# A change to a kernel

A Trainium2 kernel in raw Bass. Each change is traced through the code before it is run; then its result is given, and at the end why.

## The inputs

The reference program's inputs, by name, type and shape:

~~~text
x: float32 [6250, 256]
src: int32 [100000]
dst: int32 [100000]
edge_type_8: int32 [100000]
node_type_4: int32 [6250]
L0_gnn_k_linears: float32 [4, 256, 256]
L0_gnn_q_linears: float32 [4, 256, 256]
L0_gnn_v_linears: float32 [4, 256, 256]
L0_gnn_a_linears: float32 [4, 256, 256]
L0_gnn_relation_att: float32 [8, 4, 64, 64]
L0_gnn_relation_msg: float32 [8, 4, 64, 64]
L0_gnn_relation_pri: float32 [8, 4]
L0_gnn_skip: float32 [4]
L0_mix_Wq: float32 [256, 256]
L0_mix_Wk: float32 [256, 256]
L0_mix_Wv: float32 [256, 256]
L0_mix_Wm: float32 [256, 256]
L0_mix_W1: float32 [512, 512]
L0_mix_W2: float32 [512, 256]
L0_mix_g1: float32 [256]
L0_mix_b1: float32 [256]
L0_mix_g2: float32 [256]
L0_mix_b2: float32 [256]
L0_ffn_attention_mask: float32 [8, 1, 1, 512]
L0_ffn_wr: float32 [256, 1]
L0_ffn_br: float32 [1]
L0_ffn_w1: float32 [256, 1024]
L0_ffn_b1: float32 [1024]
L0_ffn_w2: float32 [1024, 256]
L0_ffn_b2: float32 [256]
~~~

## The kernel

This version passes the check below. Parts that the changes do not touch are left out, as marked.

~~~python
import numpy as np
import concourse.bass as bass
from concourse import mybir
f32, i32, i16, bf16 = mybir.dt.float32, mybir.dt.int32, mybir.dt.int16, mybir.dt.bfloat16
ALU = mybir.AluOpType
ACT = mybir.ActivationFunctionType
AX = mybir.AxisListType
PEENG, DVEENG, POOLENG, SPENG = mybir.EngineType.PE, mybir.EngineType.DVE, mybir.EngineType.Pool, mybir.EngineType.SP
P = 128
N, E, C = 6250, 100000, 256
NT = -(-N // P)
NP = NT * P
LAST = N - (NT - 1) * P
GT = 4
NG = -(-NT // GT)
CC = C // P
H, DK = 4, 64
# ... lines 18 to 24 stand in the diff
HALF = CH // P
NCH = E // CH + (1 if E % CH else 0) + NT - 1
GC = 8
SG = -(-NCH // GC)
NPAIR = SG * GC // 2
PG = GC // 2
ROWS = GC * HALF
SLOTS = ROWS + 2
WEIGH_LAG, SUM_LAG, ADD_LAG = 5, 6, 7
# ... lines 34 to 39 left out
LN_EPS, ATT_EPS = 1e-5, 1e-6
# ... lines 41 to 43 left out
KT = -(-KK // P)
KLAST = KK - (KT - 1) * P
KG = -(-KT // GT)
AW = C + H
HM = 32
HC = P // HM
# ... lines 50 to 55 left out
NR, NRB, NQ3, NFR = 16, 3, 3, 3
# ... lines 57 to 59 left out
ACC_PARTS = 7
EX0 = C - H
# ... lines 62 to 65 left out
class Psum:
    def __init__(self, nc):
        self.bank = [nc.alloc_psum_tensor(f"bank{i}", [P, 512], f32) for i in range(8)]
        self.full = [nc.alloc_semaphore(f"bank{i}_full") for i in range(8)]
        self.empty = [nc.alloc_semaphore(f"bank{i}_empty") for i in range(8)]
        self.fillings, self.turn, self.named = [0] * 8, {}, {}
    def take(self, ring, *name):
        self.turn[ring] = (self.turn.get(ring, -1) + 1) % len(ring)
        b = ring[self.turn[ring]]
        self.fillings[b] += 1
        self.named[name] = (b, self.fillings[b])
        return b, self.fillings[b]
    def at(self, *name):
        return self.named[name]
    def note(self, name):
        self.named[(name,)] = list(self.fillings)
class DmaRing:
    def __init__(self, nc, name, n, parts=1, sems=None, begun=0):
        self.sems, self.parts, self.begun = sems or [nc.alloc_semaphore(f"{name}{i}") for i in range(n)], parts, begun
    def sem(self, i):
        return self.sems[i % len(self.sems)]
    def done(self, i):
        return self.begun + 16 * self.parts * (i // len(self.sems) + 1)
def sort_edges(nc, d_dst, d_row, d_sorted, d_place, d_total, room, iota_row, iota_p, unsorted):
# ... lines 90 to 93 left out
    work, dma = nc.alloc_semaphore("sort_work"), nc.alloc_semaphore("sort_dma")
    lo = 0
    def part(*shape, dt=None):
# ... lines 97 to 102 left out
    before, same = part(P), part(2, P)
# ... lines 104 to 107 left out
    def step(ins):
        ins.then_inc(work, 1)
        G.wait_ge(work, 1)
        G.sem_clear(work)
# ... lines 112 to 156 left out
        step(G.tensor_tensor(out=moved, in0=moved, in1=a[:, NF - 1:NF], op=ALU.add))
        move(lambda: G.dma_start(d_total[:, :], moved),
             lambda: G.dma_start(other, d_total.rearrange("(o e) u -> o (e u)", o=1).to_broadcast([P, P])))
        step(G.tensor_tensor(out=other, in0=other, in1=before, op=ALU.mult))
# ... lines 161 to 170 left out
def build(nc, x, src, dst, etype, ntype, kW, qW, vW, aW, att, msg, pri, skip, mWq, mWk, mWv, mWm,
          mW1, mW2, g1, b1, g2, b2, wr, br, fw1, fb1, fw2, fb2, out):
    V, A, G, TE, S = nc.vector, nc.scalar, nc.gpsimd, nc.tensor, nc.sync
# ... lines 174 to 191 left out
    at = [0]
    def room(n):
        lo = at[0]
# ... lines 195 to 197 left out
    def view(lo, n, pat=None, dt=None, **kw):
        ap = arena[:, lo:lo + n]
        if dt is not None:
            ap = ap.bitcast(dt)
        return ap.rearrange(pat, **kw) if pat else ap
# ... lines 203 to 208 left out
    KVX = view(room(CC * (P + HC)), CC * (P + HC), "p (c n) -> p c n", c=CC)
# ... lines 210 to 217 left out
        lo = sm[0]
# ... lines 219 to 223 left out
    mv = tiny(GT * 2).rearrange("p (t s) -> p t s", s=2)
    var, rstd, nt_tmp, shift = tiny(GT), tiny(GT), tiny(GT), tiny(GT)
    g1T, b1T = tiny(CC), tiny(CC)
# ... lines 227 to 241 left out
    scale = [tiny(H) for _ in range(2)]
# ... lines 243 to 246 left out
    lo = lo_S + 3072
# ... lines 248 to 260 left out
    lo = lo_N
# ... lines 262 to 273 left out
    lo = lo_S
# ... lines 275 to 277 left out
    is_t, before, colsum, colend = (view(lo + i * T * NT, T * NT, "p (t j) -> p t j", t=T) for i in range(4)); lo += 4 * T * NT
# ... lines 279 to 290 left out
    lo = lo_E
# ... lines 292 to 300 left out
    lo = lo_E
# ... lines 302 to 306 left out
    brk = view(lo, CG * HALF * 3 * P // 2, "p (g j k e) -> p g j k e", dt=bf16, g=CG, j=HALF, k=3); lo += CG * HALF * 3 * P // 2
    linkP = view(lo, 3 * CG * HALF, "p (k g j) -> p k g j", k=3, g=CG); lo += 3 * CG * HALF
    first_bf, first_f = view(lo, SG, dt=bf16)[0:1, 0:SG], view(lo + SG, SG)[0:1, :]; lo += 2 * SG
    assert lo <= lo_E + E_SIZE
    lo = lo_R
    MW = MT * P
    y2 = view(lo, MT * C, "p (t n) -> p t n", t=MT); lo += MT * C
# ... lines 314 to 320 stand in the diff
    prod = view(lo, 2 * HALF * C); lo += 2 * HALF * C
    lo_ring = lo
    ring = view(lo, NR * HALF * KV, "p (c j n) -> p c j n", c=NR, j=HALF); lo += NR * HALF * KV
    lo = max(lo, lo_slots_end)
    WQ = view(lo, CC * C, "p (c n) -> p c n", c=CC); lo += CC * C
    WM = view(lo, CC * C, "p (c n) -> p c n", c=CC); lo += CC * C
# ... lines 327 to 329 left out
    xTs = [view(lo + i * CC * MW, CC * MW, "p (c n) -> p c n", c=CC) for i in range(2)]; lo += 2 * CC * MW
    base = view(lo, MT * C, "p (t n) -> p t n", t=MT); lo += MT * C
    relB = [view(lo + i * CH, CH, dt=bf16) for i in range(NRB)]; lo += NRB * CH
    oh = [view(lo + i * CH, CH, dt=bf16) for i in range(2)]; lo += 2 * CH
# ... lines 334 to 342 left out
    q3r = [view(lo + i * 2 * 3 * C // 2, 2 * 3 * C // 2, "p (c s n) -> p c s n", dt=bf16, c=2, s=3) for i in range(NQ3)]; lo += NQ3 * 3 * C
    assert lo <= ARENA, lo
    lo = lo_R
# ... lines 346 to 365 left out
    ntr2 = [view(lo + i * 512, 512, dt=i32) for i in range(2)]; lo += 1024
# ... lines 367 to 369 left out
    pk = [view(lo + i * GT * 2 * C, GT * 2 * C, "p (t n) -> p t n", t=GT) for i in range(2)]; lo += 2 * GT * 2 * C
    yb = [view(lo + i * C, C) for i in range(NY)]; lo += NY * C
    assert lo <= ARENA, lo
# ... lines 373 to 379 stand in the diff
        return nc.alloc_semaphore(name)
    numbers, consts, cleared, blocks_cleared, nt_float, types_split = sem("numbers"), sem("consts"), sem("cleared"), sem("blocks_cleared"), sem("nt_float"), sem("types_split")
# ... lines 382 to 387 left out
    oh_made, scored, dve_step, targets_made, weighed = sem("oh_made"), sem("scored"), sem("dve_step"), sem("targets_made"), sem("weighed")
# ... lines 389 to 392 left out
    mix_cleared, k_elu, kx_summed, kx_copied, kvx_ready, q_elu, norm_ready, y2_normed, mix_base = (
        sem("mix_cleared"), sem("k_elu"), sem("kx_summed"), sem("kx_copied"), sem("kvx_ready"), sem("q_elu"), sem("norm_ready"), sem("y2_normed"), sem("mix_base"))
# ... lines 395 to 402 left out
    mixw_in, mbase_in, mbase_out = sem("mixw_in"), DmaRing(nc, "mbase_in", 1), DmaRing(nc, "mbase_out", 1)
# ... lines 404 to 408 left out
    relB_in, q3_in = DmaRing(nc, "relB_in", NRB), DmaRing(nc, "q3_in", NQ3, 2)
    brk_in, xTs_in = DmaRing(nc, "brk_in", NFR, 2), DmaRing(nc, "xTs_in", 2)
# ... lines 411 to 422 left out
    def x_loaded(g):
        return x_in.done(g) + (16 if g == NG - 1 else 0)
    def mtiles(g):
        return list(range(g * MT, min(NT, (g + 1) * MT)))
    def picked_in(g):
# ... lines 428 to 433 stand in the diff
        return d[g * MW:g * MW + len(mtiles(g)) * P, :].rearrange("(t p) n -> p t n", p=P)
    def last_of(g):
        return (g + 1) * PG - 1
    def tensor_program():
        def transpose(dst_ps, src_ap):
            return TE.transpose(dst_ps, src_ap, ident)
        def types():
            TE.wait_ge(consts, 3)
            TE.wait_ge(nt_float, 1)
            b, k = psum.take(PRO, "nt")
            TE.transpose(bank[b][:, 0:NT], ntN, ident[0:NT, 0:NT]).then_inc(full[b], 1)
            TE.wait_ge(types_split, 1)
            b, k = psum.take(PRO, "before")
# ... lines 447 to 478 left out
        def sum_keys(g):
            TE.wait_ge(mix_cleared, 1)
            for h, tiles in enumerate(halves_of(g)):
                TE.wait_ge(k_elu, 2 * g + h + 1)
                for tile in tiles:
                    i, rows = tile % GT, P if tile < NT - 1 else LAST
# ... lines 485 to 535 left out
        def typed(s):
# ... lines 537 to 540 left out
            if s % 8 == 0:
                _, w_at = nc.values_load_multi_w_load_instructions(
# ... lines 543 to 562 left out
        def table_rows(s, m):
# ... lines 564 to 570 left out
            for h2, (b, k) in enumerate(both):
                half = slice(h2 * DK, (h2 + 1) * DK)
# ... lines 573 to 592 left out
        def nodes():
            TE.wait_ge(kx_copied, CC)
            turn_x(0)
            for s in range(-1, NTS):
# ... lines 597 to 606 left out
                if s == 0:
                    TE.wait_ge(slots_known, 2)
                    TE.wait_ge(msg_in, 16 * 4)
                    for c in range(CC):
                        for r0 in range(0, R, 4):
                            ba, ka = psum.at("att", c, r0)
                            TE.wait_ge(empty[ba], ka)
# ... lines 614 to 618 left out
                if s == SUMS_SLOT:
                    turn_sums()
# ... lines 621 to 735 stand in the diff
                TE.wait_ge(ex_put, g)
                TE.wait_ge(scale_made, g)
            transpose(bank[GB][0:H * ROWS, 0:P], Sg[g % 2].rearrange("p h c j -> p (h c j)")).then_inc(rows_turned, 1)
        def turn_ends(g):
            TE.wait_ge(tops_made, g + 1)
            to, rows = bank[GB], top_row[g % 2]
            for lo_, col in ((C_A, rows[:, 0:1]), (C_L, rows[:, P - 1:P])):
                ins = TE.matmul(to[0:1, lo_:lo_ + H * SLOTS].rearrange("p (h s) -> p h s", h=H)[:, :, 1:1 + ROWS], lhsT=col,
                                rhs=ident[0:H * ROWS, 0:H * ROWS].rearrange("p (h r) -> p h r", h=H), start=True, stop=True, is_transpose=True)
            ins.then_inc(ends_turned, 1)
        def turn_carry(g):
            TE.wait_ge(chained, g + 1)
            TE.matmul(bank[GB][:, C_F:C_F + H], lhsT=ones[0:1, :], rhs=f_arg[g % 2], start=True, stop=True)
# ... lines 749 to 751 left out
        def turn_weights(g):
            TE.wait_ge(ex_rows, g + 1)
            TE.transpose(bank[GB][:, C_EX:C_EX + H * ROWS], ex_row[g % 2], ident[0:H * ROWS, 0:H * ROWS]).then_inc(ex_turned, 1)
# ... lines 755 to 760 left out
        work = mix()
        for b in range(8):
            TE.wait_ge(empty[b], psum.at("tables")[b])
# ... lines 764 to 777 stand in the diff
                turn_weights(g - 1)
            next(work, None)
        for _ in work:
            pass
        TE.wait_ge(ex_put, SG)
        TE.wait_ge(scale_made, SG)
        def split_types(tile):
            g, i4 = divmod(tile, GT)
            TE.wait_ge(averaged, g + 1)
            b, k = psum.take(ALL, "ag", tile)
# ... lines 788 to 822 left out
        for part in range(2):
# ... lines 824 to 868 left out
    def scalar_program():
        def norms(g):
# ... lines 871 to 876 left out
            for i in range(n):
                A.activation(xns[g % NXN][:, i, 0:C], xs[g % NX][:, i, :], ACT.Identity, bias=sh[:, i:i + 1],
                             scale=sh[:, GT + i:GT + i + 1]).then_inc(xn_ready, 1)
            A.wait_ge(xn_ready, through(g))
            for i in range(n):
                A.activation(xs[g % NX][:, i, :], xs[g % NX][:, i, :], ACT.Identity, bias=sh[:, i:i + 1],
                             scale=sh[:, 2 * GT + i:2 * GT + i + 1]).then_inc(base_made, 1)
# ... lines 884 to 930 left out
        def table_rows(s, m):
            if m == 0:
                if s == 0:
                    A.wait_ge(xT_out, 16 * NG)
                if s >= NTAB:
                    A.wait_ge(tab_out.sem(s - NTAB), tab_out.done(s - NTAB))
            for h2 in range(2 if m == 3 else 1):
                b, k = psum.at("tab", s, m, h2)
                A.wait_ge(full[b], k)
                A.copy(tabs[s % NTAB][:, :, m * P + h2 * DK:m * P + (h2 + 1) * DK], bank[b][:, :].rearrange("p (r n) -> p r n", r=R)).then_inc(empty[b], 1)
        def turn_sums():
            b, k = psum.at("kxT")
            A.wait_ge(full[b], k)
            A.copy(KXT, bank[b][:, :].rearrange("p (i n) -> p i n", i=CC)).then_inc(empty[b], 1)
        for g in range(NX, NG - 1):
            A.wait_ge(base_out.sem(g), base_out.done(g))
        turn_x(0)
        for s in range(-1, NTS):
# ... lines 949 to 958 left out
                table_rows(s, 2)
                table_rows(s, 3)
# ... lines 961 to 978 stand in the diff
                    A.wait_ge(full[b], k)
                    if g:
                        bh, kh = psum.at("ap", g - 1, len(mtiles(g - 1)) - 1)
                        A.wait_ge(full[bh], kh)
# ... lines 983 to 1000 stand in the diff
                    A.wait_ge(full[bf], kf)
                    b, k = psum.at("wm", g)
# ... lines 1003 to 1036 stand in the diff
            A.wait_ge(ex_turned, g + 1)
            A.wait_ge(scored, last_of(g) + 1)
            lo_ = g * GC % NR
            A.copy(ring[:, lo_:lo_ + GC, :, EX0:C].rearrange("p c j h -> p (c j) h"),
                   bank[GB][:, C_EX:C_EX + H * ROWS].rearrange("p (h r) -> p r h", h=H)).then_inc(ex_put, 1)
# ... lines 1042 to 1055 stand in the diff
            lo_, hi_ = NT * AW * i // ACC_PARTS, NT * AW * (i + 1) // ACC_PARTS
            A.activation(acc[:, lo_:hi_], ones[:, 0:1].to_broadcast([P, hi_ - lo_]), ACT.Copy, scale=0.0).then_inc(acc_cleared, 1)
# ... lines 1058 to 1071 stand in the diff
            b, k = psum.at("ag", tile)
            A.wait_ge(full[b], k)
            if tile >= NMA:
                bm, km = psum.at("a", tile - NMA)
                A.wait_ge(full[bm], km)
            A.copy(aT[tile % NMA], bank[b][:, 0:C].rearrange("p (c n) -> p c n", c=CC)).then_inc(empty[b], 1)
        def finish_group(g):
# ... lines 1079 to 1081 left out
            if g >= 2:
                A.wait_ge(pair_out.sem(g - 2), pair_out.done(g - 2))
                A.wait_ge(weights_done, g - 1)
            for i4 in range(n):
                A.activation(pair[s][:, i4, 0:C], x1[g % NX1][:, i4, :], ACT.Identity, bias=shift[:, i4:i4 + 1],
                             scale=rstd[:, i4:i4 + 1]).then_inc(xl_ready, 1)
# ... lines 1088 to 1102 left out
        for _ in finishing:
# ... lines 1104 to 1129 left out
    def vector_program():
        n_step = 0
        def step(ins):
            nonlocal n_step
            ins.then_inc(dve_step, 1)
            n_step += 1
            return n_step
        def rsqrt(v, y, tmp, t, between=iter(())):
            V.wait_ge(dve_step, t)
            t = step(V.tensor_scalar(y.bitcast(i32), v.bitcast(i32), -0.5, float(0x5F3759DF), ALU.mult, ALU.add))
            for _ in range(3):
                V.wait_ge(dve_step, t)
                t = step(V.tensor_tensor(out=tmp, in0=y, in1=y, op=ALU.mult))
                V.wait_ge(dve_step, t)
                next(between, None)
                t = step(V.scalar_tensor_tensor(out=tmp, in0=tmp, scalar=-0.5, in1=v, op0=ALU.mult, op1=ALU.mult))
                V.wait_ge(dve_step, t)
                next(between, None)
                t = step(V.scalar_tensor_tensor(out=y, in0=tmp, scalar=1.5, in1=y, op0=ALU.add, op1=ALU.mult))
            return t
# ... lines 1150 to 1463 left out
        for s in range(-1, NTS):
# ... lines 1465 to 1473 left out
            if s == FLAG_SLOT:
                b, k = psum.at("first")
                V.wait_ge(full[b], k)
                V.tensor_scalar(first_is, bank[b][:, 0:SG], iota_p, None, ALU.is_equal).then_inc(empty[b], 1)
# ... lines 1478 to 1486 left out
            if s == VALUES_SLOT:
                b, k = psum.at("kvm")
                V.wait_ge(full[b], k)
                for c in range(CC):
                    V.tensor_scalar(KVX[:, c, P:], bmask[:, ::HM], KX[:, c, C:XN1], None, ALU.mult).then_inc(kvx_ready, 1)
                for c in range(CC):
                    ins = V.scalar_tensor_tensor(out=KVX[:, c, 0:P], in0=bank[b][:, c * P:(c + 1) * P], scalar=1.0 / N, in1=bmask,
# ... lines 1494 to 1498 left out
        def row_stats(lo_, parts):
            for i, part in enumerate(parts):
                t = step(V.bn_stats(stats[:, lo_ + i, :], part))
            V.wait_ge(dve_step, t)
            for i in range(len(parts)):
# ... lines 1504 to 1530 stand in the diff
                        t = step(V.tensor_scalar(zn[:, i], both[:, :, P:], ATT_EPS, None, ALU.add))
                        V.wait_ge(dve_step, t)
                        t = step(V.reciprocal(zn[:, i], zn[:, i]))
                        V.wait_ge(dve_step, t)
                        for c in range(CC):
                            ins = V.scalar_tensor_tensor(
# ... lines 1537 to 1568 stand in the diff
        V.wait_ge(rel_out, 16)
        V.wait_ge(brk_out, 64)
        def make_oh(p):
            V.wait_ge(relB_in.sem(p), relB_in.done(p))
# ... lines 1573 to 1575 left out
            V.tensor_scalar(oh[p % 2], relB[p % NRB], iota_p, None, ALU.is_equal).then_inc(oh_made, 1)
        def product(p, i):
            c = 2 * p + i
            if i == 0:
                V.wait_ge(rows_in.sem(p), rows_in.done(p))
# ... lines 1581 to 1584 left out
            V.tensor_tensor(out=prod[:, i * HALF * C:(i + 1) * HALF * C].rearrange("p (j n) -> p j n", j=HALF),
                            in0=bank[b][:, :].rearrange("p (j n) -> p j n", j=HALF), in1=ring[:, c % NR, :, 0:C], op=ALU.mult).then_inc(empty[b], 1)
        def score(p):
# ... lines 1588 to 1590 left out
            g, at_ = divmod(p, PG)
            if at_ == 0 and g >= 2:
                V.wait_ge(rows_turned, g - 1)
            V.tensor_reduce(Sg[g % 2][:, :, 2 * at_:2 * at_ + 2, :].rearrange("p h c j -> p c j h"),
                            prod.rearrange("p (c j h d) -> p c j h d", c=2, j=HALF, h=H), AX.X, ALU.add).then_inc(scored, 1)
# ... lines 1596 to 1621 left out
        def shift_rows(g):
            V.wait_ge(carry_turned, g + 1)
            marks, rows, to = breaks[g % NFR], top_row[g % 2], bank[GB][0:H * ROWS, :]
# ... lines 1625 to 1636 left out
        def load_places(g):
            nonlocal a_at
            _, a_at = nc.values_load_multi_w_load_instructions(
                offr[0:1, NCP + g * GC:NCP + (g + 1) * GC], engines=[DVEENG], min_val=0, max_val=(NT - 1) * AW,
                skip_runtime_bounds_check_because="a chunk's tile is below the number of tiles")
        def scale_sums(g):
# ... lines 1643 to 1649 left out
            V.tensor_tensor(out=sums.rearrange("p (h d) -> p h d", h=H), in0=acc[:, H:][:, bass.ds(a_at[0], C)].rearrange("p (h d) -> p h d", h=H),
                            in1=scale[g % 2].unsqueeze(2).to_broadcast([P, H, DK]), op=ALU.mult).then_inc(acc_scaled, 1)
            V.tensor_tensor(out=den, in0=acc[:, bass.ds(a_at[0], H)], in1=scale[g % 2], op=ALU.mult).then_inc(acc_scaled, 1)
            V.wait_ge(acc_scaled, 2 * g + 2)
        def add_chunk(c):
# ... lines 1655 to 1660 left out
            V.tensor_tensor(out=o, in0=acc[:, bass.ds(a_at[c % GC], AW)], in1=bank[b][:, 0:AW], op=ALU.add).then_inc(empty[b], 1)
        a_at = None
        work = mix()
        make_oh(0)
        make_oh(1)
        for p in range(NPAIR + ADD_LAG):
            g, at_ = divmod(p, PG)
            a = p - ADD_LAG
            if a >= 0 and a % PG == 0:
                scale_sums(a // PG)
            for i in range(2):
                if a >= 0:
# ... lines 1673 to 1682 stand in the diff
                load_places((a + 1) // PG)
            if p + 2 < NPAIR:
                make_oh(p + 2)
            next(work, None)
            if WEIGH_LAG <= p < NPAIR + WEIGH_LAG:
                edge_targets(p - WEIGH_LAG)
            if at_ == 0 and 1 <= g <= SG:
                chain_rows(g - 1)
            next(work, None)
        for _ in work:
            pass
        b, k = psum.at("sum", 2 * NPAIR - 1)
        V.wait_ge(empty[b], k)
        V.wait_ge(mix_base, MG)
# ... lines 1697 to 1711 left out
        def split_types(tile):
# ... lines 1713 to 1717 left out
            if tile >= NMA:
                bm, km = psum.at("a", tile - NMA)
# ... lines 1720 to 1780 left out
        for _ in finishing:
# ... lines 1782 to 1833 left out
        step(V.scalar_tensor_tensor(out=klo, in0=klo, scalar=1.0, in1=eqm, op0=ALU.add, op1=ALU.mult))
# ... lines 1835 to 1852 left out
        V.tensor_tensor(out=selv, in0=selv, in1=eqm, op=ALU.add).then_inc(cols_ready, 1)
# ... lines 1854 to 1987 left out
    def sync_program():
# ... lines 1989 to 2073 left out
        def load_q(p):
            nonlocal q_at
            if 2 * p % GC == 0:
                _, q_at = nc.values_load_multi_w_load_instructions(
# ... lines 2078 to 2082 left out
            for c in (2 * p, 2 * p + 1):
                S.dma_start(q3r[p % NQ3][:, c % 2].rearrange("p s n -> p (s n)"), d_q3[bass.ds(q_at[c % GC], P), :]).then_inc(q3_in.sem(p), 16)
        def load_marks(g):
# ... lines 2086 to 2088 left out
            S.dma_start(breaks[g % NFR], d_brk[g * GC:(g + 1) * GC, :].rearrange("(o c) (j m) -> o (c j) m", o=1, j=HALF).to_broadcast([H, ROWS, 3 * P])).then_inc(brk_in.sem(g), 16)
            for_heads = d_link[:, g * ROWS:(g + 1) * ROWS].rearrange("(o k) r -> o k r", o=1)
            S.dma_start(links[g % NFR][:, :, :, 1:1 + ROWS], for_heads.unsqueeze(2).to_broadcast([1, 3, H, ROWS]), allow_slow_non_contiguous=True).then_inc(brk_in.sem(g), 16)
        def mix():
# ... lines 2093 to 2097 left out
            def load_xT(g):
                w = len(mtiles(g)) * P
                if g >= 2:
                    b, k = psum.at("w1", g - 2, 1)
                    S.wait_ge(full[b], k)
                S.dma_start(xTs[g % 2][:, :, 0:w], d_xT[:, :, g * MW:g * MW + w].rearrange("c p n -> p c n")).then_inc(xTs_in.sem(g), 16)
            def load_base(g):
                n = len(mtiles(g))
                if g:
                    S.wait_ge(mbase_out.sem(g - 1), mbase_out.done(g - 1))
                S.dma_start(base[:, 0:n, :], mrows_of(d_base, g)).then_inc(mbase_in.sem(g), 16)
            for g in range(2):
# ... lines 2110 to 2133 stand in the diff
        S.wait_ge(brk_out, 64)
        S.wait_ge(off_in, 16)
        S.wait_ge(links_cleared, 1)
        work = mix()
        next(work)
# ... lines 2139 to 2142 left out
        for i in range(NTS - NKQV, NTS):
            S.wait_ge(q_out.sem(i), q_out.done(i))
        for p in range(NQ3):
            load_q(p)
        for p in range(NPAIR + SUM_LAG):
            if p >= 2 and p - 2 + NRB < NPAIR:
                load_rel(p - 2 + NRB)
            if p >= 1 and p - 1 + NQ3 < NPAIR:
                load_q(p - 1 + NQ3)
# ... lines 2152 to 2159 stand in the diff
        b, k = psum.at("sum", 2 * NPAIR - 1)
        S.wait_ge(empty[b], k)
        b, k = psum.at("w2", MG - 1)
# ... lines 2163 to 2219 left out
~~~

## The check

Each version is built for the chip and then run in the instruction-level simulator with its race detector on. The run must end, and the outputs must be finite and agree with the reference within bounds. A version can fail by a data race, a semaphore race, a deadlock, NaN or inf, wrong values, a read of memory that it has not written, or a refusal by the build. The simulator fills memory that was never written with NaN and refuses most reads of bytes that still belong to an earlier tile.

## Change 1, to the kernel above

~~~diff
--- before.py
+++ after.py
@@ -18,7 +18,8 @@
 R, T = 8, 4
 MT = 2
 MG = -(-NT // MT)
-MIX_LEAD, MIX_DELAY = 4, 10
+MIX_LEAD, MIX_DELAY, MIX_PERIOD = 8, 20, 34
+AT_WQ, AT_AP, AT_M1, AT_WM, AT_M2, AT_W1, AT_W2 = (0, 1), (5, 6), 8, (11, 12), 18, (21, 22, 24, 25, 27, 28, 30, 31), (2, 4, 7, 9)
 NTS = (N + T * (P - 1)) // P
 KQV, KV = 3 * C, 2 * C
 CH = 256
@@ -314,7 +315,7 @@
     mT = view(lo, CC * MW, "p (c n) -> p c n", c=CC); lo += CC * MW
     QE = mT
     hT = view(lo, 4 * MW, "p (c n) -> p c n", c=4); lo += 4 * MW
-    QT = hT[:, 2:4, :]
+    QT = view(lo, CC * MW, "p (c n) -> p c n", c=CC); lo += CC * MW
     xh = view(lo, MT * C, "p (t n) -> p t n", t=MT); lo += MT * C
     zn = view(lo, MT * CC * HC, "p (t c h) -> p t c h", t=MT, c=CC); lo += MT * CC * HC
     so = [view(lo + i * 2 * CH, 2 * CH, "p (c j n) -> p c j n", c=2, j=HALF) for i in range(2)]; lo += 4 * CH
@@ -373,7 +374,7 @@
     psum = Psum(nc)
     bank, full, empty = psum.bank, psum.full, psum.empty
     PRO, KEYS, SLOT, TAB, ALL = (0, 1, 2), (4, 5), (0, 1, 2, 3), (4, 5, 6, 7), (0, 1, 2, 3, 4, 5, 6, 7)
-    QB, SB, GB, BG = (0, 1, 5), (2, 3), 4, (6, 7)
+    QB, SB, GB, BG, BH = (0, 1, 5), (2, 3), 4, (6,), (7,)
     KX_ACC, INV = (3, 6), 7
     C_A, C_L, C_IN, C_EX, C_F = P, P + H * SLOTS, P + 2 * H * SLOTS, P + 2 * H * SLOTS + 2, P + 2 * H * SLOTS + 2 + H * ROWS
     def sem(name):
@@ -428,6 +429,14 @@
         return pk_in.done(g) - 16 * (GT - len(picked_of(g)))
     def at_nodes(nodes, s):
         return bass.IndirectOffsetOnAxis(ap=nodes[:, s:s + 1], axis=0)
+    def quarters(first):
+        now = -first
+        def until(g, q):
+            nonlocal now
+            while now < g * MIX_PERIOD + q:
+                now += 1
+                yield
+        return until
     def rows_of(d, g):
         return d[g * 512:g * 512 + len(tiles_of(g)) * P, :].rearrange("(t p) n -> p t n", p=P)
     def mrows_of(d, g):
@@ -621,115 +630,121 @@
                 if s == VALUES_SLOT:
                     values_of_sums()
         def mix():
-            def last_product(g, i):
+            until = quarters(MIX_LEAD)
+            def last_product(g, part):
+                i, half = divmod(part, 2)
+                n = len(mtiles(g))
+                if i >= n:
+                    return
+                if part == 0:
+                    for o2 in range(2):
+                        b1_, k1_ = psum.at("w1", g, o2)
+                        TE.wait_ge(empty[b1_], k1_)
+                    b, k = psum.take(BH, "w2", g)
+                    TE.wait_ge(empty[b], k - 1)
                 b, k = psum.at("w2", g)
-                for kc in range(4):
+                for kc in (2 * half, 2 * half + 1):
                     ins = TE.matmul(bank[b][:, i * C:(i + 1) * C], lhsT=hT[:, kc, i * P:(i + 1) * P], rhs=W2[:, kc, :],
                                     start=kc == 0, stop=kc == 3)
-                if i == len(mtiles(g)) - 1:
+                if part == 2 * n - 1:
                     ins.then_inc(full[b], 1)
-            for _ in range(MIX_LEAD):
-                yield
+            yield from until(0, 0)
             TE.wait_ge(mixw_in, 16 * 7)
             for g in range(MG + 1):
-                if g and len(mtiles(g - 1)) > 1:
-                    last_product(g - 1, 1)
-                yield
+                if g < MG:
+                    n = len(mtiles(g))
+                    w = n * P
+                    TE.wait_ge(xTs_in.sem(g), xTs_in.done(g))
+                    b, k = psum.take(BG, "wq", g)
+                    TE.wait_ge(empty[b], k - 1)
+                    for c in range(CC):
+                        yield from until(g, AT_WQ[c])
+                        for kc in range(CC):
+                            ins = TE.matmul(bank[b][:, c * w:(c + 1) * w], lhsT=WQ[:, kc, c * P:(c + 1) * P], rhs=xTs[g % 2][:, kc, 0:w], start=kc == 0, stop=kc == CC - 1)
+                    ins.then_inc(full[b], 1)
+                if g:
+                    for part in range(2):
+                        yield from until(g, AT_W2[part])
+                        last_product(g - 1, part)
+                if g < MG:
+                    for i in range(n):
+                        yield from until(g, AT_AP[i])
+                        if i == 0:
+                            TE.wait_ge(q_elu, g + 1)
+                        b, k = psum.take(BG, "ap", g, i)
+                        TE.wait_ge(empty[b], k - 1)
+                        for c in range(CC):
+                            ins = TE.matmul(bank[b][:, c * (P + HC):(c + 1) * (P + HC)], lhsT=QT[:, c, i * P:(i + 1) * P], rhs=KVX[:, c, :],
+                                            start=True, stop=True)
+                        ins.then_inc(full[b], 1)
+                if g:
+                    yield from until(g, AT_W2[2])
+                    last_product(g - 1, 2)
+                if g < MG:
+                    yield from until(g, AT_M1)
+                    b, k = psum.take(BG, "m1T", g)
+                    TE.wait_ge(empty[b], k - 1)
+                    for c in range(CC):
+                        for i in range(n):
+                            ins = transpose(bank[b][:, c * w + i * P:c * w + (i + 1) * P], xh[:, i, c * P:(c + 1) * P])
+                    ins.then_inc(full[b], 1)
+                if g:
+                    yield from until(g, AT_W2[3])
+                    last_product(g - 1, 3)
                 if g == MG:
                     return
-                n = len(mtiles(g))
-                w = n * P
-                TE.wait_ge(xTs_in.sem(g), xTs_in.done(g))
-                b, k = psum.take(BG, "wq", g)
-                TE.wait_ge(empty[b], k - 1)
-                for c in range(CC):
-                    for kc in range(CC):
-                        ins = TE.matmul(bank[b][:, c * w:(c + 1) * w], lhsT=WQ[:, kc, c * P:(c + 1) * P], rhs=xTs[g % 2][:, kc, 0:w], start=kc == 0, stop=kc == CC - 1)
-                ins.then_inc(full[b], 1)
-                yield
-                yield
-                TE.wait_ge(q_elu, g + 1)
+                b, k = psum.take(BG, "wm", g)
                 for i in range(n):
-                    b, k = psum.take(BG, "ap", g, i)
+                    yield from until(g, AT_WM[i])
                     TE.wait_ge(empty[b], k - 1)
                     for c in range(CC):
-                        ins = TE.matmul(bank[b][:, c * (P + HC):(c + 1) * (P + HC)], lhsT=QT[:, c, i * P:(i + 1) * P], rhs=KVX[:, c, :],
-                                        start=True, stop=True)
-                    ins.then_inc(full[b], 1)
-                yield
-                yield
-                ba, ka = psum.at("ap", g, n - 1)
-                TE.wait_ge(empty[ba], ka)
-                b, k = psum.take(BG, "m1T", g)
+                        ins = TE.matmul(bank[b][:, i * C:(i + 1) * C], lhsT=hT[:, c, i * P:(i + 1) * P], rhs=WM[:, c, :],
+                                        start=c == 0, stop=c == CC - 1)
+                ins.then_inc(full[b], 1)
+                yield from until(g, AT_M2)
+                bw, kw = psum.at("wm", g)
+                TE.wait_ge(empty[bw], kw)
+                b, k = psum.take(BH, "m2T", g)
                 TE.wait_ge(empty[b], k - 1)
                 for c in range(CC):
                     for i in range(n):
                         ins = transpose(bank[b][:, c * w + i * P:c * w + (i + 1) * P], xh[:, i, c * P:(c + 1) * P])
                 ins.then_inc(full[b], 1)
-                yield
-                yield
-                bm, km = psum.at("m1T", g)
-                TE.wait_ge(empty[bm], km)
-                b, k = psum.take(BG, "wm", g)
-                TE.wait_ge(empty[b], k - 1)
-                for i in range(n):
-                    for c in range(CC):
-                        ins = TE.matmul(bank[b][:, i * C:(i + 1) * C], lhsT=hT[:, c, i * P:(i + 1) * P], rhs=WM[:, c, :],
-                                        start=c == 0, stop=c == CC - 1)
-                ins.then_inc(full[b], 1)
-                yield
-                yield
-                bw, kw = psum.at("wm", g)
-                TE.wait_ge(empty[bw], kw)
-                b, k = psum.take(BG, "m2T", g)
-                TE.wait_ge(empty[b], k - 1)
-                for c in range(CC):
-                    for i in range(n):
-                        ins = transpose(bank[b][:, c * w + i * P:c * w + (i + 1) * P], xh[:, i, c * P:(c + 1) * P])
-                ins.then_inc(full[b], 1)
-                yield
-                yield
-                bm, km = psum.at("m2T", g)
-                TE.wait_ge(empty[bm], km)
-                for oc in range(4):
-                    if oc % 2 == 0:
-                        b, k = psum.take(BG, "w1", g, oc // 2)
+                for part, at_ in enumerate(AT_W1):
+                    yield from until(g, at_)
+                    oc, half = divmod(part, 2)
+                    if part == 0:
+                        bm, km = psum.at("m2T", g)
+                        TE.wait_ge(empty[bm], km)
+                    if part % 4 == 0:
+                        b, k = psum.take((BG, BH)[oc // 2], "w1", g, oc // 2)
                         TE.wait_ge(empty[b], k - 1)
-                    for kc in range(4):
+                    for kc in (2 * half, 2 * half + 1):
                         rhs = xTs[g % 2][:, kc, 0:w] if kc < CC else mT[:, kc - CC, 0:w]
                         ins = TE.matmul(bank[b][:, oc % 2 * w:(oc % 2 + 1) * w], lhsT=W1[:, kc, oc * P:(oc + 1) * P], rhs=rhs, start=kc == 0, stop=kc == 3)
-                    if oc % 2:
+                    if part % 4 == 3:
                         ins.then_inc(full[b], 1)
-                    yield
-                yield
-                for o2 in range(2):
-                    b1_, k1_ = psum.at("w1", g, o2)
-                    TE.wait_ge(empty[b1_], k1_)
-                b, k = psum.take(BG, "w2", g)
-                TE.wait_ge(empty[b], k - 1)
-                last_product(g, 0)
-                yield
-        def expand(p):
-            for c in (2 * p, 2 * p + 1):
-                b, k = psum.take(QB, "q", c)
-                TE.wait_ge(empty[b], k - 1)
-                if c == 2 * p:
-                    TE.wait_ge(oh_made, p + 1)
-                    TE.wait_ge(q3_in.sem(p), q3_in.done(p))
-                for j in range(HALF):
-                    for s in range(3):
-                        ins = TE.matmul(bank[b][:, j * C:(j + 1) * C], lhsT=oh[p % 2][:, (c % 2 * HALF + j) * P:(c % 2 * HALF + j + 1) * P],
-                                        rhs=q3r[p % NQ3][:, c % 2, s, :], start=s == 0, stop=s == 2)
-                ins.then_inc(full[b], 1)
-        def scatter(p):
+        def expand(c):
+            p = c // 2
+            b, k = psum.take(QB, "q", c)
+            TE.wait_ge(empty[b], k - 1)
+            if c == 2 * p:
+                TE.wait_ge(oh_made, p + 1)
+                TE.wait_ge(q3_in.sem(p), q3_in.done(p))
+            for j in range(HALF):
+                for s in range(3):
+                    ins = TE.matmul(bank[b][:, j * C:(j + 1) * C], lhsT=oh[p % 2][:, (c % 2 * HALF + j) * P:(c % 2 * HALF + j + 1) * P],
+                                    rhs=q3r[p % NQ3][:, c % 2, s, :], start=s == 0, stop=s == 2)
+            ins.then_inc(full[b], 1)
+        def scatter(c):
+            p = c // 2
             TE.wait_ge(targets_made, p + 1)
-            for c in (2 * p, 2 * p + 1):
-                TE.wait_ge(weighed, c + 1)
-                b, k = psum.take(SB, "sum", c)
-                TE.wait_ge(empty[b], k - 1)
-                for j in range(HALF):
-                    ins = TE.matmul(bank[b][:, 0:AW], lhsT=so[p % 2][:, c % 2, j, :], rhs=ring[:, c % NR, j, EX0:EX0 + AW], start=j == 0, stop=j == HALF - 1)
-                ins.then_inc(full[b], 1)
+            TE.wait_ge(weighed, c + 1)
+            b, k = psum.take(SB, "sum", c)
+            TE.wait_ge(empty[b], k - 1)
+            for j in range(HALF):
+                ins = TE.matmul(bank[b][:, 0:AW], lhsT=so[p % 2][:, c % 2, j, :], rhs=ring[:, c % NR, j, EX0:EX0 + AW], start=j == 0, stop=j == HALF - 1)
+            ins.then_inc(full[b], 1)
         def turn_scores(g):
             TE.wait_ge(scored, last_of(g) + 1)
             if g:
@@ -764,14 +779,20 @@
         for p in range(NPAIR + SUM_LAG):
             g, at_ = divmod(p, PG)
             if p < NPAIR:
-                expand(p)
+                expand(2 * p)
+            next(work, None)
+            if p < NPAIR:
+                expand(2 * p + 1)
             if at_ == 0 and 1 <= g <= SG:
                 turn_scores(g - 1)
             if at_ == 1 and 1 <= g <= SG:
                 turn_carry(g - 1)
             next(work, None)
             if p >= SUM_LAG:
-                scatter(p - SUM_LAG)
+                scatter(2 * (p - SUM_LAG))
+            next(work, None)
+            if p >= SUM_LAG:
+                scatter(2 * (p - SUM_LAG) + 1)
             if at_ == 0 and 1 <= g <= SG:
                 turn_ends(g - 1)
             if at_ == 1 and 1 <= g <= SG:
@@ -961,18 +982,12 @@
             if s == SUMS_SLOT:
                 turn_sums()
         def mix():
-            for _ in range(MIX_LEAD):
-                yield
+            until = quarters(MIX_LEAD)
+            yield from until(0, AT_WQ[1] + 1)
             A.wait_ge(mixw_in, 16 * 7)
             for g in range(MG + 1):
-                yield
-                if g:
-                    n_before = len(mtiles(g - 1))
-                    b, k = psum.at("w2", g - 1)
-                    A.wait_ge(full[b], k)
-                    A.wait_ge(mix_base, g - 1)
-                    A.copy(y2[:, 0:n_before, :], bank[b][:, 0:n_before * C].rearrange("p (t n) -> p t n", t=n_before)).then_inc(empty[b], 1)
                 if g < MG:
+                    yield from until(g, AT_WQ[1] + 1)
                     n = len(mtiles(g))
                     w = n * P
                     b, k = psum.at("wq", g)
@@ -983,18 +998,21 @@
                     both = bank[b][:, 0:CC * w].rearrange("p (c n) -> p c n", c=CC)
                     A.activation(QE[:, :, 0:w], both, ACT.Exp)
                     A.activation(QT[:, :, 0:w], both, ACT.Relu).then_inc(empty[b], 1)
-                for _ in range(4):
-                    yield
-                if g < MG:
+                    yield from until(g, AT_M1 + 1)
                     b, k = psum.at("m1T", g)
-                    A.wait_ge(full[b], k)
                     if g:
                         bh, kh = psum.at("w2", g - 1)
                         A.wait_ge(full[bh], kh)
+                    A.wait_ge(full[b], k)
                     A.copy(hT[:, 0:CC, 0:w], bank[b][:, 0:CC * w].rearrange("p (c n) -> p c n", c=CC)).then_inc(empty[b], 1)
-                yield
-                yield
-                yield
+                if g:
+                    yield from until(g, AT_W2[3] + 1)
+                    n_before = len(mtiles(g - 1))
+                    b, k = psum.at("w2", g - 1)
+                    A.wait_ge(full[b], k)
+                    A.wait_ge(mix_base, g - 1)
+                    A.copy(y2[:, 0:n_before, :], bank[b][:, 0:n_before * C].rearrange("p (t n) -> p t n", t=n_before)).then_inc(empty[b], 1)
+                yield from until(g, AT_M2 - 1)
                 A.wait_ge(norm_ready, g + 1)
                 if g < MG:
                     bf, kf = psum.at("m1T", g)
@@ -1003,34 +1021,30 @@
                     for i in range(n):
                         ins = A.activation(xh[:, i, :], bank[b][:, i * C:(i + 1) * C], ACT.Identity, bias=shift[:, i:i + 1], scale=rstd[:, i:i + 1])
                     ins.then_inc(empty[b], 1)
+                    yield from until(g, AT_M2 + 1)
+                    b, k = psum.at("m2T", g)
+                    A.wait_ge(full[b], k)
+                    if g:
+                        bh, kh = psum.at("w1", g - 1, 1)
+                        A.wait_ge(full[bh], kh)
+                    for c in range(CC):
+                        ins = A.activation(mT[:, c, 0:w], bank[b][:, c * w:(c + 1) * w], ACT.Identity, bias=b1T[:, c:c + 1], scale=g1T[:, c:c + 1])
+                    ins.then_inc(empty[b], 1)
                 if g:
+                    yield from until(g, AT_M2 + 2)
                     for i in range(n_before):
                         ins = A.activation(y2[:, i, :], y2[:, i, :], ACT.Identity, bias=shift[:, MT + i:MT + i + 1], scale=rstd[:, MT + i:MT + i + 1])
                     ins.then_inc(y2_normed, 1)
                 if g == MG:
                     return
-                yield
-                b, k = psum.at("m2T", g)
-                A.wait_ge(full[b], k)
-                if g:
-                    bh, kh = psum.at("w1", g - 1, 1)
-                    A.wait_ge(full[bh], kh)
-                for c in range(CC):
-                    ins = A.activation(mT[:, c, 0:w], bank[b][:, c * w:(c + 1) * w], ACT.Identity, bias=b1T[:, c:c + 1], scale=g1T[:, c:c + 1])
-                ins.then_inc(empty[b], 1)
-                yield
-                yield
-                yield
                 for o2 in range(2):
+                    yield from until(g, AT_W1[4 * o2 + 3] + 1)
                     b, k = psum.at("w1", g, o2)
                     A.wait_ge(full[b], k)
                     if o2 == 0:
                         bh, kh = psum.at("wm", g)
                         A.wait_ge(full[bh], kh)
                     A.activation(hT[:, 2 * o2:2 * o2 + 2, 0:w], bank[b][:, 0:2 * w].rearrange("p (c n) -> p c n", c=2), ACT.Relu).then_inc(empty[b], 1)
-                    yield
-                    yield
-                yield
         def group_weights(g):
             A.wait_ge(shifted, g + 1)
             A.activation(ex_row[g % 2], ex_row[g % 2], ACT.Exp).then_inc(ex_rows, 1)
@@ -1042,14 +1056,14 @@
             if g >= 2:
                 A.wait_ge(acc_scaled, 2 * g - 2)
             A.activation(scale[g % 2], bank[GB][:, C_F:C_F + H], ACT.Exp, scale=first_is[:, g:g + 1]).then_inc(scale_made, 1)
-        def weigh(c):
+        def weigh(c, j):
             A.wait_ge(ex_put, c // GC + 1)
-            for j in range(HALF):
-                rows = ring[:, c % NR, j, :]
-                for h in range(H):
-                    seg = rows[:, C + h * DK:C + (h + 1) * DK]
-                    ins = A.activation(seg, seg, ACT.Copy, scale=rows[:, EX0 + h:EX0 + h + 1])
-            ins.then_inc(weighed, 1)
+            rows = ring[:, c % NR, j, :]
+            for h in range(H):
+                seg = rows[:, C + h * DK:C + (h + 1) * DK]
+                ins = A.activation(seg, seg, ACT.Copy, scale=rows[:, EX0 + h:EX0 + h + 1])
+            if j == HALF - 1:
+                ins.then_inc(weighed, 1)
         for i in LAST_TAB:
             A.wait_ge(tab_out.sem(i), tab_out.done(i))
         for i in range(ACC_PARTS):
@@ -1058,14 +1072,12 @@
         work = mix()
         for p in range(NPAIR + SUM_LAG):
             g, at_ = divmod(p, PG)
-            next(work, None)
-            if at_ == 1 and 1 <= g <= SG:
-                group_weights(g - 1)
-            if WEIGH_LAG <= p < NPAIR + WEIGH_LAG:
-                weigh(2 * (p - WEIGH_LAG))
-            next(work, None)
-            if WEIGH_LAG <= p < NPAIR + WEIGH_LAG:
-                weigh(2 * (p - WEIGH_LAG) + 1)
+            for i in range(2 * HALF):
+                next(work, None)
+                if i == 0 and at_ == 1 and 1 <= g <= SG:
+                    group_weights(g - 1)
+                if WEIGH_LAG <= p < NPAIR + WEIGH_LAG:
+                    weigh(2 * (p - WEIGH_LAG) + i // HALF, i % HALF)
         for _ in work:
             pass
         def turn_ag(tile):
@@ -1504,27 +1516,20 @@
                 t = step(V.bn_aggr(mv[:, lo_ + i, :], stats[:, lo_ + i, :]))
             return t
         def mix():
-            for _ in range(MIX_LEAD):
-                yield
+            until = quarters(MIX_LEAD)
+            yield from until(0, AT_AP[0] - 2)
             V.wait_ge(mixw_in, 16 * 7)
             for g in range(MG + 1):
-                yield
-                yield
                 if g < MG:
+                    yield from until(g, AT_AP[0] - 2)
                     n = len(mtiles(g))
                     w = n * P
                     b, k = psum.at("wq", g)
                     V.wait_ge(empty[b], k)
                     V.scalar_tensor_tensor(out=QT[:, :, 0:w], in0=QE[:, :, 0:w], scalar=1.0, in1=QT[:, :, 0:w],
                                            op0=ALU.min, op1=ALU.add).then_inc(q_elu, 1)
-                if g:
-                    n_before = len(mtiles(g - 1))
-                    b, k = psum.at("w2", g - 1)
-                    V.wait_ge(empty[b], k)
-                    t = row_stats(MT, [y2[:, i, :] for i in range(n_before)])
-                yield
-                if g < MG:
                     for i in range(n):
+                        yield from until(g, AT_AP[i] + 1)
                         b, k = psum.at("ap", g, i)
                         both = bank[b][:, 0:CC * (P + HC)].rearrange("p (c n) -> p c n", c=CC)
                         V.wait_ge(full[b], k)
@@ -1537,32 +1542,43 @@
                                 out=xh[:, i, c * P:(c + 1) * P].rearrange("p (h d) -> p h d", h=HC), in0=both[:, c, 0:P].rearrange("p (h d) -> p h d", h=HC),
                                 scalar=float(N), in1=zn[:, i, c, :].unsqueeze(2).to_broadcast([P, HC, HM]), op0=ALU.mult, op1=ALU.mult)
                         ins.then_inc(empty[b], 1)
-                for _ in range(4):
-                    yield
+                if g:
+                    yield from until(g, AT_WM[1])
+                    n_before = len(mtiles(g - 1))
+                    b, k = psum.at("w2", g - 1)
+                    V.wait_ge(empty[b], k)
+                    t = row_stats(MT, [y2[:, i, :] for i in range(n_before)])
+                yield from until(g, AT_WM[1] + 1)
                 if g < MG:
                     b, k = psum.at("wm", g)
                     V.wait_ge(full[b], k)
                     t = row_stats(0, [bank[b][:, i * C:(i + 1) * C] for i in range(n)])
                 lo_, hi_ = (0 if g < MG else MT), (MT + n_before if g else n)
+                v, y, tmp = var[:, lo_:hi_], rstd[:, lo_:hi_], nt_tmp[:, lo_:hi_]
                 V.wait_ge(dve_step, t)
-                t = step(V.tensor_scalar(var[:, lo_:hi_], mv[:, lo_:hi_, 1], LN_EPS, None, ALU.add))
-                t = rsqrt(var[:, lo_:hi_], rstd[:, lo_:hi_], nt_tmp[:, lo_:hi_], t)
+                t = step(V.tensor_scalar(v, mv[:, lo_:hi_, 1], LN_EPS, None, ALU.add))
                 V.wait_ge(dve_step, t)
-                V.scalar_tensor_tensor(out=shift[:, lo_:hi_], in0=mv[:, lo_:hi_, 0], scalar=-1.0, in1=rstd[:, lo_:hi_],
+                t = step(V.tensor_scalar(y.bitcast(i32), v.bitcast(i32), -0.5, float(0x5F3759DF), ALU.mult, ALU.add))
+                for turn in range(3):
+                    yield from until(g, AT_WM[1] + 2 + turn)
+                    V.wait_ge(dve_step, t)
+                    t = step(V.tensor_tensor(out=tmp, in0=y, in1=y, op=ALU.mult))
+                    V.wait_ge(dve_step, t)
+                    t = step(V.scalar_tensor_tensor(out=tmp, in0=tmp, scalar=-0.5, in1=v, op0=ALU.mult, op1=ALU.mult))
+                    V.wait_ge(dve_step, t)
+                    t = step(V.scalar_tensor_tensor(out=y, in0=tmp, scalar=1.5, in1=y, op0=ALU.add, op1=ALU.mult))
+                V.wait_ge(dve_step, t)
+                V.scalar_tensor_tensor(out=shift[:, lo_:hi_], in0=mv[:, lo_:hi_, 0], scalar=-1.0, in1=y,
                                        op0=ALU.mult, op1=ALU.mult).then_inc(norm_ready, 1)
-                yield
-                yield
                 if g:
+                    yield from until(g, AT_M2 + 4)
                     V.wait_ge(y2_normed, g)
-                    V.wait_ge(mbase_in.sem(g - 1), mbase_in.done(g - 1))
                     into, part = base[:, 0:n_before, :], y2[:, 0:n_before, :]
                     t = step(V.tensor_tensor(out=part, in0=part, in1=g2row.unsqueeze(1).to_broadcast([P, n_before, C]), op=ALU.mult))
+                    yield from until(g, AT_M2 + 6)
                     V.wait_ge(dve_step, t)
+                    V.wait_ge(mbase_in.sem(g - 1), mbase_in.done(g - 1))
                     V.tensor_tensor(out=into, in0=into, in1=part, op=ALU.add).then_inc(mix_base, 1)
-                if g == MG:
-                    return
-                for _ in range(8):
-                    yield
         V.wait_ge(empty[GB], psum.at("tables")[GB])
         V.memset(bank[GB][0:1, C_A:C_A + 2 * H * SLOTS], -BIG)
         V.wait_ge(off_in, 16)
@@ -1673,10 +1689,13 @@
                     add_chunk(2 * a + i)
                 if p < NPAIR:
                     product(p, i)
+                if i == 0:
+                    next(work, None)
             if at_ == 0 and 1 <= g <= SG:
                 row_tops(g - 1)
             if at_ == 1 and 1 <= g <= SG:
                 shift_rows(g - 1)
+            next(work, None)
             if p < NPAIR:
                 score(p)
             if (a + 1) % PG == 0 and 0 <= a + 1 < NPAIR:
@@ -2110,24 +2129,19 @@
                 load_xT(g)
             load_base(0)
             yield
-            for _ in range(MIX_LEAD + MIX_DELAY):
-                yield
+            until = quarters(MIX_LEAD + MIX_DELAY)
             for g in range(MG + 1):
-                for _ in range(10):
-                    yield
+                yield from until(g, AT_M2 + 7)
                 if g:
                     S.wait_ge(mix_base, g)
                     S.dma_start(mrows_of(d_base, g - 1), base[:, 0:len(mtiles(g - 1)), :]).then_inc(mbase_out.sem(g - 1), 16)
                 if g == MG:
                     return
-                for _ in range(5):
-                    yield
+                yield from until(g, MIX_PERIOD - 1)
                 if g:
                     load_base(g)
                 if g + 2 < MG:
                     load_xT(g + 2)
-                yield
-                yield
         q_at = None
         for g in range(NG - NXN, NG):
             S.wait_ge(xn_out.sem(g), xn_out.done(g))
@@ -2152,8 +2166,8 @@
             g, at_ = divmod(p, PG)
             if at_ == 3 and g + 2 < SG:
                 load_marks(g + 2)
-            next(work, None)
-            next(work, None)
+            for _ in range(4):
+                next(work, None)
         for _ in work:
             pass
         S.wait_ge(mbase_out.sem(MG - 1), mbase_out.done(MG - 1))
~~~

### Trace

1. The hunks, in order.
 - Constants: `MIX_LEAD, MIX_DELAY, MIX_PERIOD = 8, 20, 34`, and the `AT_*` positions.
 - Arena: `QT` leaves `hT[:, 2:4]` for its own CC*MW words.
 - PSUM: `BG` becomes bank 6 only and `BH` is bank 7.
 - `quarters` is a position counter.
 - TE `mix`: re-timed, with w1 and w2 split into parts. `expand` and `scatter` go per chunk, and there are four `next` per pair.
 - Scalar `mix`: re-timed. `weigh` goes per `(c, j)`, and the pair loop has four `next`.
 - Vector `mix`: `rsqrt` is inlined and spread out, with two more `next` in the loop.
 - Sync `mix`: re-timed, with four `next`.

2. Space and the life of `QT`. MW = 2*128 = 256, so the new view is 512 fp32, or 2 KiB per partition. Later, `lo = max(lo, lo_slots_end)` may absorb it. The total cannot be formed from the printed lines. Scalar writes `QT` at position 2 and waits for `full` of `"ap", g - 1` first. Vector updates it after `empty` of wq. TE reads it after `q_elu`. No gap there.

3. `hT` and `mT` (alias `QE`). The copy into `hT[:, 0:CC]` waits for `full` of `"w2", g - 1`, so its last readers are finished. The ReLU into `hT[:, 0:2]` waits for `full` of wm. The ReLU into `hT[:, 2:4]` follows the w2 wait on the same queue. `QE` is rewritten after Scalar's own wait for `full` of `"w1", g - 1, 1`. `mT` is written after m2T is full, which comes behind `q_elu`. All are ordered.

4. Banks. Bank 6 is taken as wq, ap0, ap1, m1T, wm, w1_0. Bank 7 is taken as m2T, w1_1, w2, with w2(g) taken in trip g+1 at position 2. Each take waits for `empty` at k-1. Do split accumulations clear each other? In bank 7 the four matmuls of tile 0 finish before tile 1 has `start`. In each w1 bank, column block oc finishes before oc+1. The Trainium skill's PSUM page says a first matmul clears written bits, not data, so finished column blocks keep their sums. This closes.

5. The counter in numbers. `now = -8` at the start, and the zero-based call c resumes with now = c-8. Code at position q of trip g therefore runs in call c = 34g + q + 8. In pair p the calls are 4p+0 to 4p+3 on TE, Scalar and Vector alike. Call parity equals the parity of q, and 34g mod 16 = 2g, so over g every phase of that parity is visited.

6. Sample trips.
 - g = 0: wq ends at call 9 (p = 2) and Scalar evacuates it at call 10. Vector forms `q_elu` at 11 and TE multiplies at 13.
 - ap1 (position 6) waits for Vector's release of ap0, also position 6. Can Vector be stuck behind a later TE instruction before that call? Its product of chunk 2p+1 needs the `expand` after TE's `next` 0, and `shift_rows` needs `turn_carry`, which TE issues before `next` 1. Both precede the same-numbered call, so this closes.
 - m1T at 8 waits for Vector at 7. wm at 11 waits for Scalar's copy at 9.

7. Edge work between the calls. For a pair with at_ == 1, Scalar's new loop does `next` 0, then `group_weights(g - 1)`, then later `next` 1, 2 and 3. `group_weights` issues the Exp with `ex_rows` and then blocks at `A.wait_ge(ex_turned, g + 1)`. TE raises `ex_turned` in `turn_weights(g - 1)`. That call sits after the second `scatter`, so after TE's `next` 0, 1 and 2 and before `next` 3. In the old order TE had just one `next` ahead of `turn_weights`, matched by Scalar's `next` ahead of `group_weights`. Now TE runs two calls, 4p+1 and 4p+2, that Scalar cannot have reached.

8. Does TE's mix in such a call wait on something Scalar does in call 4p+1 or 4p+2? At call 4p+2 (phase 6 mod 16, q even) the Scalar partner must be at least two positions earlier. At call 4p+1 (q odd) one is enough. The TE waits:
 - w2 at 2 needs the w1_1 release at 32 of the trip before, a gap of 4.
 - ap at 5 needs Scalar at 2 through Vector.
 - wm at 11 needs 9.
 - w1 at 21 needs the m2T release at 19.
 - m2T at 18 has `bw, kw = psum.at("wm", g)` and `TE.wait_ge(empty[bw], kw)`. The release is Scalar's normalization into `xh`, placed by `until(g, AT_M2 - 1)` at 17. The gap is one and q is even.

9. Does this phase occur? The call is 34g + 26, and 2g + 10 ≡ 6 (mod 16) gives g = 6, 14, 22. All are below MG = 25. For g = 6, TE's call is 230 = 4*57 + 2. Pair 57 has 57 = 4*14 + 1, so edge group 14, at_ = 1. Scalar's position 17 is call 229 = 4*57 + 1, its i = 1 `next`.

10. Pair 57 traced.
 - Scalar does call 228, enters `group_weights(13)`, issues the Exp and stops at `ex_turned >= 14`. The normalization of mix trip 6 is behind that wait on the same queue.
 - TE does `expand(114)`, call 228, `expand(115)`, `turn_carry(13)`, call 229 and `scatter(102)`. In call 230 it stops at `empty[6] >= kw` for wm(6). `turn_weights(13)` is behind that wait.
 - Could an earlier increment satisfy `kw`? Bank 6 has one release per filling. Filling kw is wm(6), and only the blocked activation releases it.
 - Could TE bring the transpose forward? The Trainium skill's TensorE page lets only weight loads be pulled ahead and keeps matmuls in program order. The wait itself also heads the instruction stream. The cycle stands.

11. Is pair 57 reached? NCH = 391 + 48 = 439, SG = 55 and NPAIR = 220, so it is well inside. Trips 0 to 5 give TE calls 26, 60, 94, 128, 162, 196, phases 10, 12, 14, 0, 2, 4. At none of them does Scalar's preceding call lie behind a `group_weights` that TE has yet to feed.

12. Remaining places.
 - Vector's rstd rewrite follows `y2_normed` of the trip before.
 - `base` is loaded at Sync call 34g+27 for Vector's use at 34g+32.
 - xT of trip g+1 is requested at Sync call 34g+27, ahead of TE's wait in call 34g+39.
 - `weighed` is still raised once per chunk.
 None of these fails earlier.

13. Weighing. The accesses examined are ordered. The unseen arena total is the only space doubt, and growth is 2 KiB at most. The circular wait between `empty[6]` of wm(6) and `ex_turned` 14 follows from program order alone, whatever the timing. The expectation is a hang in pair 57.

Verdict before the run: it deadlocks (chance of passing: 4 in 100).

### Result

The version deadlocked.

~~~text
DeadlockException: Deadlock detected!
simulate(): machine quiescent with 6 timeline(s) still parked — deadlock:
  Core 0: PE waits for ACT, ACT waits for PE.
  The program has branches, so an instruction said to be still to come may never run.
  Core 0: PE is stuck at I-5236 (EventSemaphore, just before kernel.py:448): bank6_empty (Sem114) is 144 and must be >= 145. ACT I-15260 (Activation, kernel.py:1022) would add 1, but comes 9 instructions after I-15248, where ACT is stuck; 133 more instructions would add to it.
  Core 0: ACT is stuck at I-15248 (EventSemaphore, just before kernel.py:1054): ex_turned (Sem154) is 13 and must be >= 14. PE I-5247 (Matmult, kernel.py:769) would add 1, but comes 8 instructions after I-5236, where PE is stuck; 41 more instructions would add to it.
  Core 0: DVE is stuck at I-25119 (TensorTensor, kernel.py:1601): bank5_full (Sem105) is 154 and must be >= 155. PE I-5256 (Matmult, kernel.py:736) would add 1, but comes 15 instructions after I-5236, where PE is stuck; 132 more instructions would add to it.
  Core 0: SP is stuck at I-44952 (FusedRegOps, just before kernel.py:2103): bank0_full (Sem100) is 92 and must be >= 93. PE I-5263 (Matmult, kernel.py:736) would add 1, but comes 21 instructions after I-5236, where PE is stuck; 133 more instructions would add to it.
  Core 0: PL is stuck at I-41812 (RegisterMove, just before kernel.py:1975): bank3_full (Sem103) is 93 and must be >= 94. PE I-5245 (Matmult, kernel.py:746) would add 1, but comes 7 instructions after I-5236, where PE is stuck; 194 more instructions would add to it.
~~~

## Trying a fix

Steps 7 to 10 found it. PE's bank6_empty 144 against 145 is wm(6)'s release, nine instructions behind ACT's stop; ACT's ex_turned 13 against 14 is turn_weights(13), eight behind PE's. The other lines follow from PE. turn_weights must precede TE's call 4p+1; ACT's first weigh already needs ex_put.

~~~diff
--- before.py
+++ after.py
@@ -788,4 +788,5 @@
             if at_ == 1 and 1 <= g <= SG:
                 turn_carry(g - 1)
+                turn_weights(g - 1)
             next(work, None)
             if p >= SUM_LAG:
@@ -796,6 +797,4 @@
             if at_ == 0 and 1 <= g <= SG:
                 turn_ends(g - 1)
-            if at_ == 1 and 1 <= g <= SG:
-                turn_weights(g - 1)
             next(work, None)
         for _ in work:
~~~

With turn_weights before call 4p+1, TE waits only for Scalar's Exp after call 4p and Vector's shift_rows before call 4p+1. shift_rows needs expand(2p+1) and turn_carry, both issued already, and sums from pair p-1 or earlier. No new PSUM space is used, and the order inside bank GB stays. The remaining risks are the unseen arena total, a left-out wait, and a race in trips after 6 that the hang concealed. Chance of passing: 84 in 100.

The patched version passed the check.

The pass confirms the moved `turn_weights` and, in the simulator, the later trips; it was not run on a chip. It cures the fault. It gives up the two scatters and the two mix calls that stood between `turn_carry` and `turn_weights`. "turn_weights must precede TE's call 4p+1" is too strict: by step 8 a gap of one is enough at that call, so preceding call 4p+2 would do, untested. No other printed place needs mending.

## Why change 1 failed

The deciding order stands in the code, and each engine holds to it: an increment placed behind a blocking wait cannot release what that wait depends on. Before the change TE and Scalar each made one `next` of the pair ahead of this exchange, so TE's mix could not run past Scalar's there. A chip would hang too, since the waits are circular in program order whatever the timing.

The trace in hindsight. The verdict before the run was right. Steps 7 to 10 decided it, and they hold: they compared the calls that TE and Scalar make ahead of the exchange, found the gap of one at position 18, and solved for the trip.

DVE waits for bank 5, which chunk 116 fills in pair 58, and PL waits for bank 3, which chunk 103 fills, so TE stopped between `scatter(102)` and `scatter(103)`.

Step 12 is too broad on `rstd`: trip 0 raises no `y2_normed`, so that wait orders the rewrite only from trip 2 on. In trip 1 Vector first waits for `full` of wm(1), and TE has by then waited for `empty` of wm(0), which Scalar raises after reading `rstd`, so the rewrite is ordered there too.

Step 2's arena total rests on left-out lines. The build produced a program, so space is settled. The first run left step 12's accesses beyond trip 6 open; the patched version ran through them and passed the check.

To carry over. When interleaved work is cut into more steps per loop trip on several in-order engines, count for each blocking exchange of the outer loop how many steps each engine runs before it. Then test every cross-engine gap of the interleaved work against that difference at each phase of the loop.
